# A change to a kernel

A Trainium2 kernel in raw Bass. Each change is traced through the code before it is run; then its result is given, and at the end why.

## The inputs

From the reference program:

~~~python
kernel_name = 'mk_xattn_ffn_d2_seqx_r8_a98c64'
~~~

The reference program's inputs, by name, type and shape:

~~~text
x: float32 [4, 256, 256]
ctx_1024: float32 [4, 256, 128]
L0_xattn_in_proj_w: float32 [256, 128]
L0_xattn_conv_w: float32 [256, 4]
L0_xattn_conv_b: float32 [256]
L0_xattn_x_proj_w: float32 [40, 256]
L0_xattn_dt_proj_w: float32 [256, 8]
L0_xattn_dt_proj_b: float32 [256]
L0_xattn_A_log: float32 [256, 16]
L0_xattn_D: float32 [256]
L0_ffn_norm1_w: float32 [256]
L0_ffn_norm2_w: float32 [256]
L0_ffn_wq: float32 [256, 2048]
L0_ffn_wk: float32 [256, 512]
L0_ffn_wv: float32 [256, 512]
L0_ffn_wo: float32 [2048, 256]
L0_ffn_gate_w: float32 [256, 8]
L0_ffn_w1: float32 [8, 256, 512]
L0_ffn_w3: float32 [8, 256, 512]
L0_ffn_w2: float32 [8, 512, 256]
L1_xattn_Wq: float32 [128, 128]
L1_xattn_bq: float32 [128]
L1_xattn_Wk: float32 [128, 128]
L1_xattn_bk: float32 [128]
L1_ffn_gate_w: float32 [1024, 256]
L1_ffn_gate_b: float32 [1024]
L1_ffn_val_w: float32 [1024, 256]
L1_ffn_val_b: float32 [1024]
L1_ffn_out_w: float32 [256, 1024]
L1_ffn_out_b: float32 [256]
~~~

## The kernel

This version passes the check below. Parts that the changes do not touch are left out, as marked.

~~~python
import math
from contextlib import ExitStack
import numpy as np
import concourse.bass as bass
from concourse import mybir
F32 = mybir.dt.float32
F32R = mybir.dt.float32r
BF16 = mybir.dt.bfloat16
U32 = mybir.dt.uint32
ALU = mybir.AluOpType
ACT = mybir.ActivationFunctionType
AX = mybir.AxisListType.X
P = 128
B, S, D, C = 4, 256, 256, 128
T = B * S
NT = T // P
KD = D // P
DI, NS, DC, DR = 256, 16, 4, 8
EH = DI // P
H, KV, HD = 16, 4, 128
NP = H // 2
E, F = 8, 512
FT = F // P
HID = 4 * D
HT = HID // P
EPS = 1e-5
ROUND = 1.5 * 2.0 ** 23
MASKED = -2.0e38
SM = 1.0 / math.sqrt(HD)
WE = KD * F * 2 + FT * D
COLS = dict(conv_w=(0, EH * DC), conv_b=(8, EH), dt_b=(10, EH), D=(12, EH), A_log=(14, EH * NS),
            norm1=(46, KD), norm2=(48, KD), bq=(50, 1), bk=(51, 1))
NCOLS = 60
def counts(*names):
    return {name: n + 1 for n, name in enumerate(names)}
FILLS = 13
ROPE_FILL = [1, 2, 3, 4, 7, 8, 9, 10, 11, 12]
ROPE_BANK = [0, 0, 0, 1, 0, 0, 0, 0, 0, 0]
HC = [(h, c) for h in range(2) for c in range(2)]
PE_M = counts(*[("x", h, c) for h, c in HC], *[("qk1", j, c) for j, c in HC], ("absw",), ("bc", 0), ("bc", 1), ("dt", 0), ("dt", 1),
              *[("energy", b) for b in range(B)], *[("delta", h, c) for h, c in HC],
              *[("p1T", b) for b in range(B)], *[("yT", b) for b in range(B)])
ACT_M = counts(("sqrt",), *[("x", h, c) for h, c in HC], *[("qk1", j, c) for j, c in HC],
               *[("absw", i) for i in range(3)], ("u", 0), ("u", 1), ("z",), ("dt", 0), ("dt", 1), ("A",), ("A_neg",),
               *[("p1", t) for t in range(NT)], ("abs", 0), ("abs", 1), ("exp", 0), ("exp", 1), ("ln", 0), ("ln", 1),
               *[("p1T", b) for b in range(B)])
DVE_M = counts(("stats",), ("aggr",), ("var",), ("rstd",), ("ln_z",), *[("tap", h, k) for h in range(EH) for k in range(DC)],
               ("diag", 0), ("diag", 1), ("gam",), ("gam_r",),
               ("part1",), ("rest1",), ("part2",), ("rest2",), ("part3",),
               ("max1",), ("neg1",), ("inv1",), ("norm1",),
               *[(n, h) for h in range(EH) for n in ("one_t", "err_t", "relu", "sum", "delta", "du")],
               *[("y", h, c) for h, c in HC], *[("x1", b) for b in range(B)])
PE_X = counts(("xT", 0), ("xT", 1), ("logits",))
ACT_X = counts(*[("square", t) for t in range(6)], ("root", 0), ("hi", 0, 0), ("hi", 0, 1), ("square", 6), ("square", 7),
               ("root", 1), ("hi", 1, 0), ("hi", 1, 1), ("exp",))
DVE_X = counts(("gw_hi",), ("gw_lo",), ("var", 0), ("inv", 0), ("scaled", 0), ("lo", 0, 0), ("lo", 0, 1),
               ("var", 1), ("inv", 1), ("scaled", 1), ("lo", 1, 0), ("lo", 1, 1), ("logits",), ("top",), ("top_i",), ("top_f",),
               ("hot", 0), ("hot", 1), ("gap",), ("sum",), ("first",), ("second",), ("weighed", 0), ("weighed", 1), ("route",))
POOL_M = counts(("pads",), ("decay",), ("ones",))
def program(nc, x, ctxT, w_inT, xprojT, dt_wT, cols, wq, wk, wv, wo, gate_w, experts, wqk1,
            gate1T, val1T, out1T, gate1_b, val1_b, out1_b, ident, ident_bf, mask_bf, bc_rows, cos, sin, out):
    ctx = ExitStack()
    with ctx:
        def sb(name, shape, dt=F32, stack=ctx):
            return stack.enter_context(nc.sbuf_tensor(name, shape, dt))
        def sem(name):
            return ctx.enter_context(nc.semaphore(name))
        x_tok = sb("x_tok", [P, NT, D])
        x_hat = sb("x_hat", [P, NT, D])
# ... lines 70 to 80 left out
        sd = sb("sd", [P, NT])
        rstd = sb("rstd", [P, NT])
        rr = sb("rr", [P, NT])
        var = sb("var", [P, NT])
# ... lines 85 to 124 left out
        wo_s = sb("wo_s", [P, H, D], stack=late)
# ... lines 126 to 134 left out
        oT = sb("oT", [P, NP, 2, S], stack=late)
# ... lines 136 to 142 left out
        xt = sb("xt", [P, NT, D], stack=moe)
        xt_hi = sb("xt_hi", [P, KD, T], F32R, stack=moe)
        xt_lo = sb("xt_lo", [P, KD, T], F32R, stack=moe)
# ... lines 146 to 160 left out
        gate_a = sb("gate_a", [P, 2, 512], stack=moe)
        prod = sb("prod", [P, 2, 512], stack=moe)
        h_lo = sb("h_lo", [P, 2, FT, 512], F32R, stack=moe)
        moe.close()
        w_raw, w_hi, w_lo = (w_raw0, w_raw1), (w_hi0, w_hi1), (w_lo0, w_lo1)
# ... lines 166 to 182 left out
        ps = ctx.enter_context(nc.psum_tensor("ps", [P, 8, 512], F32))
        def c_of(name, i=0):
            a = COLS[name][0] + i
            return col[:, a:a + 1]
# ... lines 187 to 194 left out
        a_xn, a_fill, a_free, a_xfree, a_rope, a_s, a_rmax, a_max, a_exp, a_inv, a_norm, a_pT_ps, a_pT, a_o_ps, a_o, a_wo, a_h = (
            sem(n) for n in ("a_xn", "a_fill", "a_free", "a_xfree", "a_rope", "a_s", "a_rmax", "a_max", "a_exp", "a_inv",
                             "a_norm", "a_pT_ps", "a_pT", "a_o_ps", "a_o", "a_wo", "a_h"))
        q_t1, q_t2, q_w = sem("q_t1"), sem("q_t2"), sem("q_w")
        m_dve, m_act, m_pe = sem("m_dve"), sem("m_act"), sem("m_pe")
        e_whi, e_wlo, e_used, e_h1, e_h3, e_silu, e_prod, e_hhi, e_hlo, e_out, e_acc = (
            sem(n) for n in ("e_whi", "e_wlo", "e_used", "e_h1", "e_h3", "e_silu", "e_prod", "e_hhi", "e_hlo", "e_out", "e_acc"))
# ... lines 202 to 209 left out
        def bank(n, a=0, b=512):
            return ps[:, n, a:b]
        def ps_b(n):
            return ps[:, n, :].bitcast(BF16)
# ... lines 214 to 243 left out
        def _(pool):
# ... lines 245 to 247 left out
            def weigh(n, k, first):
                for h in range(EH):
                    pool.wait_ge(dve_state, n * 2 + (h + 1))
                    pool.wait_ge(act_c, n + 1)
                    if not first:
                        pool.wait_ge(pe_y, n * 2 + (h - 1))
                    pool.tensor_tensor(weighed[:, h, :], state[:, 2 * k + h, :], c_row[:, k, :], ALU.mult)\
                        .then_inc(pool_w, 1)
# ... lines 256 to 260 left out
            def divide(b, p):
                pool.wait_ge(a_inv, b * NP + (p + 1))
                for q, (lo, hi) in enumerate(((0, P), (P, 3 * P))):
                    part = probs[:, p % 2, :, lo:hi]
                    last = pool.tensor_tensor(
                        part, part, row_inv[:, p % 2, 2 * q:2 * q + 2].unsqueeze(2).to_broadcast([P, 2, hi - lo]), ALU.mult)
                last.then_inc(a_norm, 1)
            def batch(b, more):
                for p in range(NP):
                    if p + 1 < NP:
                        divide(b, p + 1)
                if more:
                    divide(b + 1, 0)
# ... lines 274 to 277 left out
            def split(j, k):
                pool.wait_ge(ld_w[k], j * 16 + 16)
                pool.wait_ge(e_used, j * 2 + (k + 1))
                pool.tensor_tensor(w_hi[k][:], w_raw[k][:], ones[:, 0:1].to_broadcast([P, WE]), ALU.mult).then_inc(e_whi, 1)
                pool.wait_ge(e_whi, j * 2 + (k + 1))
                pool.tensor_tensor(w_lo[k][:], w_raw[k][:], w_hi[k][:].bitcast(F32), ALU.subtract).then_inc(e_wlo, 1)
# ... lines 284 to 288 left out
            with pool.Fori(1, E // 2) as j:
                split(j, 0)
                split(j, 1)
            def tile(n, k):
                pool.wait_ge(f_val, n + 1)
                pool.tensor_tensor(val_f[:, k, :], val_f[:, k, :], bias_s[:, 1, :], ALU.add).then_inc(f_biased, 1)
                pool.wait_ge(f_biased, n + 1)
                pool.wait_ge(f_silu, n + 1)
                pool.tensor_tensor(hid_f[:, k, :], gate_f[:, k, :], val_f[:, k, :], ALU.mult).then_inc(f_hid, 1)
# ... lines 298 to 301 left out
        def _(act):
            act.wait_ge(dve_m, DVE_M[("var",)])
            act.activation(sd[:], var[:], ACT.Sqrt).then_inc(act_m, 1)
            act.wait_ge(ld_ctx, 48)
            for h, c in HC:
                act.wait_ge(pe_m, PE_M[("x", h, c)])
                act.activation(pre[:, h, 2 * c:2 * c + 2, DC - 1:], bank(2 * h + c).rearrange("p (b s) -> p b s", s=S),
                               ACT.Copy).then_inc(act_m, 1)
            for j, c in HC:
                act.wait_ge(pe_m, PE_M[("qk1", j, c)])
                act.activation(weighed[:, j, 512 * c:512 * c + 512], bank(4 + 2 * j + c), ACT.Identity,
                               bias=c_of("bq", j)).then_inc(act_m, 1)
            act.wait_ge(ld_l1, 48)
            for i in range(3):
# ... lines 316 to 319 left out
            for h in range(EH):
                act.wait_ge(dve_m, DVE_M[("tap", h, DC - 1)])
                act.activation(u[:, h, :], drive[:, h, :], ACT.Silu, bias=c_of("conv_b", h)).then_inc(act_m, 1)
            act.wait_ge(dve_m, DVE_M[("ln_z",)])
            act.activation(z[:], z[:], ACT.Silu).then_inc(act_m, 1)
            for c in range(2):
                act.wait_ge(pe_m, PE_M[("dt", c)])
                act.activation(dt_lo[:, 512 * c:512 * c + 512], ps[0:DR, 2 + c, :], ACT.Copy).then_inc(act_m, 1)
            a0 = COLS["A_log"][0]
            act.activation(A_neg[:], col[:, a0:a0 + EH * NS], ACT.Exp).then_inc(act_m, 1)
            act.wait_ge(act_m, ACT_M[("A",)])
            act.activation(A_neg[:], A_neg[:], ACT.Copy, scale=-1.0).then_inc(act_m, 1)
            act.wait_ge(dve_m, DVE_M[("neg1",)])
            for t in range(NT):
# ... lines 334 to 336 left out
            for h in range(EH):
                act.wait_ge(pe_m, PE_M[("delta", h, 1)])
                act.activation(state[:, 2 + h, :], ps[:, 2 * h:2 * h + 2, :].rearrange("p c t -> p (c t)"), ACT.Abs,
                               bias=c_of("dt_b", h)).then_inc(act_m, 1)
            for h in range(EH):
                act.wait_ge(act_m, ACT_M[("abs", h)])
                act.activation(state[:, h, :], state[:, 2 + h, :], ACT.Exp, scale=-1.0).then_inc(act_m, 1)
            for h in range(EH):
                act.wait_ge(act_m, ACT_M[("exp", h)])
                act.activation(state[:, 2 + h, :], state[:, h, :], ACT.Ln, bias=1.0).then_inc(act_m, 1)
            for b in range(B):
                act.wait_ge(pe_m, PE_M[("p1T", b)])
                act.activation(att1[:, :, b, :], bank(4 + b).rearrange("p (h m) -> p h m", h=2), ACT.Copy).then_inc(act_m, 1)
            def scan(n, k, first):
                act.wait_ge(pe_b, n + 1)
                if not first:
                    act.wait_ge(dve_drive, n * 2 - 2)
                act.activation(b_row[:, k, :], ps[:, 0:2, :].rearrange("p c t -> p (c t)"), ACT.Copy).then_inc(act_b, 1)
                for h in range(EH):
                    if h:
# ... lines 357 to 371 left out
            for i in range(2):
                act.wait_ge(ln_dve, [3, 7][i])
                act.activation(sd[:], var[:], ACT.Sqrt).then_inc(ln_act, 1)
            def transposed(b):
                act.wait_ge(a_fill, b * FILLS + 1)
                for kd in range(KD):
                    last = act.activation(xnT[:, kd, :], bank(0, kd * S, kd * S + S), ACT.Copy, scale=c_of("norm1", kd))
                last.then_inc(a_xfree, 1)
            def values(b):
                for t in range(2):
                    act.wait_ge(a_fill, b * FILLS + (6 + t))
                    act.activation(v_s[:, t, :], bank(t), ACT.Copy).then_inc(a_xfree, 1)
            def exps(b, p):
                act.wait_ge(a_max, b * NP + (p + 1))
                for q, (lo, hi) in enumerate(((0, P), (P, 3 * P))):
                    for m in range(2):
                        i = 2 * q + m
                        last = act.activation(probs[:, p % 2, m, lo:hi], bank(1 + 2 * (p % 2) + m, lo, hi), ACT.Exp, scale=SM,
                                              bias=neg_max[:, p % 2, i:i + 1], accum_out=row_sum[:, p % 2, i:i + 1])
                last.then_inc(a_exp, 1)
            def squares(tiles, first):
                if first:
                    act.wait_ge(a_fill, B * FILLS)
                    act.wait_ge(a_h, B)
                for t in tiles:
                    act.activation(xt[:, t, :], x_hat[:, t, :], ACT.Square, accum_out=var[:, t:t + 1]).then_inc(m_act, 1)
            def high(c):
                for kd in range(KD):
                    act.activation(xt_hi[:, kd, c * 512:c * 512 + 512], bank(4 * c + kd), ACT.Copy, scale=c_of("norm2", kd))\
                        .then_inc(m_act, 1)
            def batch(b, more):
                for p in range(NP):
                    act.wait_ge(a_pT_ps, b * NP + (p + 1))
                    act.activation(probsT[:, p % 2, :], ps[:, 5:7, :].rearrange("p c t -> p (c t)")[:, 0:768], ACT.Copy)\
                        .then_inc(a_pT, 1)
                    act.wait_ge(a_o_ps, b * NP + (p + 1))
                    act.activation(oT[:, p, :, :].rearrange("p a s -> p (a s)"), bank(7), ACT.Copy).then_inc(a_o, 1)
                    if p + 2 < NP:
                        exps(b, p + 2)
                    if p == 5 and more:
                        transposed(b + 1)
                    if p > 5 and not more:
                        squares(range(3 * (p - 6), 3 * (p - 6) + 3), p == 6)
                if more:
                    values(b + 1)
                    exps(b + 1, 0)
                    exps(b + 1, 1)
            transposed(0)
            values(0)
            exps(0, 0)
            exps(0, 1)
            with act.Fori(0, B - 1) as b:
                batch(b, True)
            batch(B - 1, False)
            act.wait_ge(m_dve, DVE_X[("var", 0)])
            act.activation(sd[:, 0:6], var[:, 0:6], ACT.Sqrt).then_inc(m_act, 1)
            act.wait_ge(m_pe, PE_X[("xT", 0)])
            high(0)
            act.wait_ge(a_h, B + 1)
            squares((6, 7), False)
            act.wait_ge(m_dve, DVE_X[("var", 1)])
            act.activation(sd[:, 6:8], var[:, 6:8], ACT.Sqrt).then_inc(m_act, 1)
            def expert(j, k, first=False):
                for g in range(8):
                    n = j * 16 + (8 * k + g)
                    act.wait_ge(e_h1, n + 1)
                    act.wait_ge(e_prod, n + 1)
                    act.activation(gate_a[:, g % 2, :], bank(2 * (g % 2)), ACT.Silu).then_inc(e_silu, 1)
                    if first and g == 1:
                        act.wait_ge(m_pe, PE_X[("xT", 1)])
                        high(1)
                if first:
                    act.wait_ge(m_dve, DVE_X[("gap",)])
                    act.activation(prob[:, 1, :], prob[:, 0, :], ACT.Exp).then_inc(m_act, 1)
            expert(0, 0, True)
            expert(0, 1)
            with act.Fori(1, E // 2) as j:
                expert(j, 0)
                expert(j, 1)
            act.wait_ge(t_dve, 3)
            act.activation(sd[:], var[:], ACT.Sqrt).then_inc(t_act, 1)
            for i in range(4):
                act.wait_ge(t_pe, i + 1)
                act.activation(x3T[:, i // 2, i % 2 * 512:i % 2 * 512 + 512], bank(i), ACT.Copy).then_inc(t_act, 1)
            act.wait_ge(t_dve, 13)
            act.activation(sd[:], var[:], ACT.Sqrt).then_inc(t_act, 1)
            def turned_x(n, k):
                act.wait_ge(f_xT, n + 1)
                act.activation(xqT[:, k, :, :], ps_b(4)[:, 0:D].rearrange("p (a t) -> p a t", a=KD), ACT.Copy).then_inc(f_xTs, 1)
            def front(n, k, ahead):
                act.wait_ge(f_gv, n * 2 + 2)
                act.activation(val_f[:, k, :], ps[:, 2:4, :].rearrange("p c t -> p (c t)"), ACT.Copy, scale=g_x[:, k, 4:5])\
                    .then_inc(f_val, 1)
                act.wait_ge(f_gate, n + 1)
                act.activation(gate_f[:, k, :], gate_f[:, k, :], ACT.Silu).then_inc(f_silu, 1)
                if ahead:
                    turned_x(n + 2, k)
            def back(n, k):
                act.wait_ge(f_hscale, n + 1)
                act.activation(hid_r[:, k, :], hid_f[:, k, :], ACT.Identity, scale=g_h[:, k, 2:3], bias=round_s[:]).then_inc(f_hround, 1)
                act.wait_ge(f_hT, n + 1)
                act.activation(hqT[:, k, :, :], ps_b(5).rearrange("p (a t) -> p a t", a=HT), ACT.Copy).then_inc(f_hTs, 1)
            turned_x(0, 0)
            turned_x(1, 1)
# ... lines 476 to 488 left out
        def _(pe):
            def mm(dst, lhsT, rhs, start=True, stop=True):
                return pe.matmul(dst, lhsT, rhs, start=start, stop=stop, skip_group_check=True)
            def mm3(dst, left, right, start, stop):
                (a_hi, a_lo), (b_hi, b_lo) = left, right
                mm(dst, a_lo, b_hi, start, False)
                mm(dst, a_hi, b_lo, False, False)
                return mm(dst, a_hi, b_hi, False, stop)
            pe.wait_ge(ld_ctx, 48)
            for h, c in HC:
                mm(bank(2 * h + c), w_in_s[:, h * P:(h + 1) * P], ctx_s[:, c * 512:c * 512 + 512]).then_inc(pe_m, 1)
            pe.wait_ge(ld_small, 7 * 16)
            for j, c in HC:
                mm(bank(4 + 2 * j + c), wqk1_s[:, j, :], ctx_s[:, c * 512:c * 512 + 512]).then_inc(pe_m, 1)
            pe.wait_ge(act_m, ACT_M[("absw", 2)])
            pe.wait_ge(pool_m, POOL_M[("ones",)])
            mm(bank(0, 0, 3), ones[:], gam_p[:]).then_inc(pe_m, 1)
            pe.wait_ge(act_m, ACT_M[("u", 1)])
            pe.wait_ge(dve_m, DVE_M[("gam",)])
# ... lines 508 to 520 left out
            for h, c in HC:
                mm(bank(2 * h + c), dt_w_s[:, h * P:(h + 1) * P], dt_lo[:, c * 512:c * 512 + 512]).then_inc(pe_m, 1)
            pe.wait_ge(dve_m, DVE_M[("norm1",)])
            for b in range(B):
# ... lines 525 to 529 left out
            def rows(n):
                pe.wait_ge(act_b, n)
                for c in range(2):
                    last = mm(bank(c), rows_s[:, bass.ds(n, 1)].to_broadcast([96, P]), bc_parts[:, c * 512:c * 512 + 512])
                last.then_inc(pe_b, 1)
                pe.wait_ge(act_c, n)
                for c in range(2):
                    last = mm(bank(2 + c), rows_s[:, bass.ds(n + NS, 1)].to_broadcast([96, P]), bc_parts[:, c * 512:c * 512 + 512])
                last.then_inc(pe_c, 1)
            def sums(n, stop):
                for h in range(EH):
                    pe.wait_ge(pool_w, n * 2 + (h + 1))
                    for c in range(2):
                        last = mm(bank(4 + 2 * h + c), ident_s[:], weighed[:, h, c * 512:c * 512 + 512], False, stop)
                    last.then_inc(pe_y, 1)
# ... lines 545 to 566 left out
            def transposed(b):
                pe.wait_ge(a_free, b * 10 + 1)
                pe.wait_ge(a_xn, b * 2 + 2)
                for kd in range(KD):
                    for t in range(2):
                        last = pe.transpose(bank(0, kd * S + t * P, kd * S + t * P + P), xn[:, t, kd * P:kd * P + P], ident_s[:])
                last.then_inc(a_fill, 1)
            def heads(b, i):
                if i == 0 or i == 4:
                    pe.wait_ge(a_xfree, b * 3 + (1 if i == 0 else 2))
                elif i == 3:
                    pe.wait_ge(a_exp, b * NP + 1)
                else:
                    pe.wait_ge(a_free, b * 10 + (i + 1))
                w, pair = (wk_s, i) if i < 2 else (wq_s, i - 2)
                for m in range(2):
                    for kd in range(KD):
                        a = (2 * pair + m) * HD
                        last = mm(bank(ROPE_BANK[i], m * S, m * S + S), w[:, kd, a:a + HD], xnT[:, kd, :], kd == 0, kd == KD - 1)
                last.then_inc(a_fill, 1)
            def values(b, t):
                pe.wait_ge(a_free, b * 10 + (4 + t))
                for kd in range(KD):
                    last = mm(bank(t), xnT[:, kd, t * P:t * P + P], wv_s[:, kd, :], kd == 0, kd == KD - 1)
                last.then_inc(a_fill, 1)
            def scores(b, p):
                pe.wait_ge(a_rope, b * 10 + (p + 5))
                pe.wait_ge(a_exp, b * NP + (p + 1))
                if p == 0:
                    pe.wait_ge(a_xfree, b * 3 + 3)
                for m in range(2):
                    s_ps = 1 + 2 * (p % 2) + m
                    key = kT[:, p // 4, p // 2 % 2, :]
                    mm(bank(s_ps, 0, P), qT[:, p, m, 0:P], key[:, 0:P], True, False)
                    mm(bank(s_ps, 0, P), ident_b[:], mask_s[:], False, True)
                    mm(bank(s_ps, P, 3 * P), qT[:, p, m, P:S], key, True, False)
                    last = mm(bank(s_ps, 2 * P, 3 * P), ident_b[:], mask_s[:], False, True)
                last.then_inc(a_s, 1)
            def turn_probabilities(b, p):
                pe.wait_ge(a_norm, b * NP + (p + 3))
                pe.wait_ge(a_pT, b * NP + (p + 1))
                if p == 0:
                    pe.wait_ge(a_h, b + 1)
                for m in range(2):
                    pe.transpose(bank(5, m * S, m * S + P), probs[:, p % 2, m, 0:P], ident_s[:])
                    pe.transpose(bank(5, m * S + P, m * S + S), probs[:, p % 2, m, P:2 * P], ident_s[:])
                    last = pe.transpose(bank(6, m * P, m * P + P), probs[:, p % 2, m, 2 * P:3 * P], ident_s[:])
                last.then_inc(a_pT_ps, 1)
            def sums_of_values(b, p):
                pe.wait_ge(a_pT, b * NP + (p + 2))
                pe.wait_ge(a_o, b * NP + (p + 1))
                kv = p // 2
                mm(bank(7), v_s[:, 0, kv * HD:(kv + 1) * HD], probsT[:, p % 2, 0:512], True, False)
                mm(bank(7).rearrange("p (m q) -> p m q", m=2)[:, :, P:S], v_s[:, 1, kv * HD:(kv + 1) * HD],
                   probsT[:, p % 2, 512:768].rearrange("p (m q) -> p m q", m=2), False, True).then_inc(a_o_ps, 1)
            def project_out(t):
                for h in range(H):
                    last = mm(bank(6, t * D, t * D + D), oT[:, h // 2, h % 2, t * P:t * P + P], wo_s[:, h, :], h == 0, h == H - 1)
                return last
            def turn_input(tiles):
                for tile in tiles:
                    for kd in range(KD):
                        last = pe.transpose(bank(4 * (tile // 4) + kd, tile % 4 * P, tile % 4 * P + P), xt[:, tile, kd * P:kd * P + P],
                                            ident_s[:])
                if tile % 4 == 3:
                    last.then_inc(m_pe, 1)
            def batch(b, more):
                for p in range(NP):
                    if p < 5:
                        heads(b, 5 + p)
                    turn_probabilities(b, p)
                    if p + 2 < NP:
                        scores(b, p + 2)
                    if p > 5 and more:
                        heads(b + 1, p - 6)
                    sums_of_values(b, p)
                    if p == 5 and more:
                        transposed(b + 1)
                if more:
                    heads(b + 1, 2)
                    heads(b + 1, 3)
                pe.wait_ge(a_o, b * NP + (NP + 1))
                project_out(0)
                if not more:
                    pe.wait_ge(m_dve, DVE_X[("scaled", 0)])
                    pe.wait_ge(a_exp, B * NP + 2)
                    turn_input(range(4))
                    turn_input(range(4, 6))
                if more:
                    values(b + 1, 0)
                    values(b + 1, 1)
                    heads(b + 1, 4)
                    scores(b + 1, 0)
                    scores(b + 1, 1)
                project_out(1).then_inc(a_wo, 1)
            transposed(0)
            for i in range(4):
                heads(0, i)
            values(0, 0)
            values(0, 1)
            heads(0, 4)
            scores(0, 0)
            scores(0, 1)
            pe.wait_ge(ld_wo, 16)
            with pe.Fori(0, B - 1) as b:
                batch(b, True)
            batch(B - 1, False)
            def expert(j, k, first=False):
                pe.wait_ge(e_wlo, j * 2 + (k + 1))
                for g in range(8):
                    c, ft = g // 4, g % 4
                    n = j * 16 + (8 * k + g)
                    if first and g == 2:
                        pe.wait_ge(m_dve, DVE_X[("scaled", 1)])
                        turn_input((6, 7))
                    if first and g % 4 == 0:
                        pe.wait_ge(m_dve, DVE_X[("lo", c, 1)])
                    for i, (free, done) in enumerate(((e_silu, e_h1), (e_prod, e_h3))):
                        pe.wait_ge(free, n + 1)
                        for kd in range(KD):
                            a = (i * KD + kd) * F + ft * P
                            last = mm3(bank(2 * (g % 2) + i), (w_hi[k][:, a:a + P], w_lo[k][:, a:a + P]),
                                       (xt_hi[:, kd, c * 512:c * 512 + 512], xt_lo[:, kd, c * 512:c * 512 + 512]),
                                       kd == 0, kd == KD - 1)
                        last.then_inc(done, 1)
                    if first and g == 4:
                        for t in range(NT):
                            for kd in range(KD):
                                last = mm3(bank(7, t * E, t * E + E), (xt_hi[:, kd, t * P:t * P + P], xt_lo[:, kd, t * P:t * P + P]),
                                           (gw_hi[:, kd, :], gw_lo[:, kd, :]), kd == 0, kd == KD - 1)
                        last.then_inc(m_pe, 1)
                for c in range(2):
                    pe.wait_ge(e_hlo, j * 16 + (8 * k + 4 * c + 4))
                    for t in range(4):
                        for ft in range(FT):
                            a = 2 * KD * F + ft * D
                            last = mm3(bank(4 + 2 * c + t // 2, t % 2 * D, t % 2 * D + D),
                                       (h_hi[:, c, ft, t * P:t * P + P], h_lo[:, c, ft, t * P:t * P + P]),
                                       (w_hi[k][:, a:a + D], w_lo[k][:, a:a + D]), ft == 0, ft == FT - 1)
                        if t % 2:
                            last.then_inc(e_used if (c, t) == (1, 3) else e_out, 1)
            expert(0, 0, True)
            expert(0, 1)
# ... lines 710 to 725 left out
            def turn_x(n, k):
                pe.wait_ge(f_ready, n + 1)
                for kd in range(KD):
                    last = pe.transpose(ps_b(4)[:, kd * P:kd * P + P], xq[:, k, kd * P:kd * P + P], ident_b[:])
                last.then_inc(f_xT, 1)
            def widen(n, k, first):
                pe.wait_ge(f_xTs, n + 1)
                for i, read in enumerate((f_gate, f_val)):
                    if not first:
                        pe.wait_ge(read, n)
                    for c in range(2):
                        for kd in range(KD):
                            a = kd * HID + c * 512
                            last = mm(bank(2 * i + c), xqT[:, k, kd, :], l1_q[:, i, a:a + 512], kd == 0, kd == KD - 1)
                    last.then_inc(f_gv, 1)
            def front(n, k, ahead1, ahead2):
                if ahead1:
                    widen(n + 1, 1 - k, False)
                if ahead2:
                    turn_x(n + 2, k)
            def back(n, k, first):
                pe.wait_ge(f_hq, n + 1)
                for i in range(HT):
                    last = pe.transpose(ps_b(5)[:, i * P:i * P + P], hq[:, k, i * P:i * P + P], ident_b[:])
                last.then_inc(f_hT, 1)
                pe.wait_ge(f_hTs, n + 1)
                if not first:
                    pe.wait_ge(f_sum, n)
                for i in range(HT):
                    last = mm(bank(6, 0, D), hqT[:, k, i, :], l1_q[:, 2, i * D:i * D + D], i == 0, i == HT - 1)
                last.then_inc(f_y, 1)
# ... lines 757 to 772 left out
        def _(dve):
            def statistics(done, base):
                for t in range(NT):
                    last = dve.bn_stats(stats[:, t, :], x_tok[:, t, :])
                last.then_inc(done, 1)
                dve.wait_ge(done, base + 1)
                for t in range(NT):
                    last = dve.bn_aggr(mv[:, t, :], stats[:, t, :])
                last.then_inc(done, 1)
                dve.wait_ge(done, base + 2)
                dve.tensor_scalar(var[:], mv[:, :, 1], EPS, None, ALU.add).then_inc(done, 1)
            dve.wait_ge(ld_x, 16)
            statistics(dve_m, 0)
            dve.wait_ge(act_m, ACT_M[("sqrt",)])
            dve.reciprocal(rstd[:], sd[:]).then_inc(dve_m, 1)
            dve.wait_ge(dve_m, DVE_M[("rstd",)])
            for t in range(NT):
# ... lines 790 to 806 left out
                dve.tensor_scalar(diag_D[:, h, :], ident_s[:], c_of("D", h), None, ALU.mult).then_inc(dve_m, 1)
# ... lines 808 to 836 left out
            for h in range(EH):
# ... lines 838 to 847 left out
                dve.wait_ge(dve_m, DVE_M[("relu", h)])
                dve.tensor_tensor(relu, relu, state[:, 2 + h, :], ALU.add).then_inc(dve_m, 1)
                dve.wait_ge(dve_m, DVE_M[("sum", h)])
                dve.tensor_tensor(d_h, relu, one_t, ALU.subtract).then_inc(dve_m, 1)
# ... lines 852 to 855 left out
            def scan(n, k, first):
# ... lines 857 to 861 left out
                for h in range(EH):
# ... lines 863 to 866 left out
                    dve.tensor_tensor_scan(state[:, 2 * k + h, :], decay[:, h, :, :].rearrange("p b s -> p (b s)"), drive[:, h, :],
                                           0.0, ALU.mult, ALU.add).then_inc(dve_state, 1)
            dve.wait_ge(dve_m, DVE_M[("du", 1)])
            scan(0, 0, True)
# ... lines 871 to 879 left out
            for b in range(B):
                dve.wait_ge(pe_m, PE_M[("yT", b)])
                xb = x_tok[:, 2 * b:2 * b + 2, :].rearrange("p t d -> p (t d)")
                dve.tensor_tensor(xb, bank(b), xb, ALU.add).then_inc(dve_m, 1)
            dve.wait_ge(dve_m, DVE_M[("x1", B - 1)])
            statistics(ln_dve, 0)
            dve.wait_ge(ln_act, 1)
            dve.reciprocal(rstd[:], sd[:]).then_inc(ln_dve, 1)
            dve.wait_ge(ln_dve, 4)
            for t in range(NT):
# ... lines 890 to 893 left out
            dve.wait_ge(ln_dve, 6)
            dve.tensor_scalar(var[:], rr[:], EPS, None, ALU.add).then_inc(ln_dve, 1)
            dve.wait_ge(ln_act, 2)
            dve.reciprocal(rr[:], sd[:]).then_inc(ln_dve, 1)
            dve.wait_ge(ln_dve, 8)
            for s, n in ((a_free, 1), (a_rope, 2), (a_exp, 2), (a_norm, 2), (a_pT, 1), (a_o, 1), (a_h, 1), (e_used, 2),
# ... lines 900 to 902 left out
            def normed(b, first):
                if not first:
                    dve.wait_ge(a_fill, b * FILLS + (1 - FILLS))
                for t in range(2):
                    dve.tensor_scalar(xn[:, t, :], x_hat[:, bass.ds(b * 2 + t, 1), :].rearrange("p a d -> p (a d)"),
                                      rr[:, bass.ds(b * 2 + t, 1)], None, ALU.mult).then_inc(a_xn, 1)
            def rope(b, i):
                dve.wait_ge(a_fill, b * FILLS + (ROPE_FILL[i] + 1))
                dve.wait_ge(a_rope, b * 10 + (i + 1))
                src = bank(ROPE_BANK[i]).rearrange("p (m s) -> p m s", m=2)
                ra = rope_a[:, i % 2, :].rearrange("p (m s) -> p m s", m=2)
                rb = rope_b[:, i % 2, :].rearrange("p (m s) -> p m s", m=2)
                h = HD // 2
                dve.tensor_tensor(ra, src, cos_s[:].unsqueeze(1).to_broadcast([P, 2, S]), ALU.mult)
                dve.tensor_tensor(rb[0:h], src[h:P], sin_s[h:P, :].unsqueeze(1).to_broadcast([h, 2, S]), ALU.mult)
                dve.tensor_tensor(rb[h:P], src[0:h], sin_s[0:h, :].unsqueeze(1).to_broadcast([h, 2, S]), ALU.mult)\
                    .then_inc(a_free, 1)
                dve.wait_ge(a_free, b * 10 + (i + 2))
                dst = kT[:, i, :, :] if i < 2 else qT[:, i - 2, :, :]
                dve.tensor_tensor(dst.rearrange("p a s -> p (a s)"), rope_a[:, i % 2, :], rope_b[:, i % 2, :], ALU.add)\
                    .then_inc(a_rope, 1)
            def maxima(b, p):
                dve.wait_ge(a_s, b * NP + (p + 1))
                s2 = ps[:, 1 + 2 * (p % 2):3 + 2 * (p % 2), :]
                dve.tensor_reduce(row_max[:, p % 2, 0:2], s2[:, :, 0:P], AX, ALU.max)
                dve.tensor_reduce(row_max[:, p % 2, 2:4], s2[:, :, P:3 * P], AX, ALU.max).then_inc(a_rmax, 1)
                dve.wait_ge(a_rmax, b * NP + (p + 1))
                dve.tensor_scalar(neg_max[:, p % 2, :], row_max[:, p % 2, :], -SM, None, ALU.mult).then_inc(a_max, 1)
            def inverse(b, p):
                dve.wait_ge(a_exp, b * NP + (p + 3))
                dve.wait_ge(a_norm, b * NP + (p + 1))
                dve.reciprocal(row_inv[:, p % 2, :], row_sum[:, p % 2, :]).then_inc(a_inv, 1)
            def ternary(b):
                for i in range(3):
                    n = b * 3 + (i + 1)
                    quarter = bass.ds(b * 512, 512)
                    dve.tensor_scalar(l1_t[:, 0, :], l1_raw[:, i, quarter], gam_r[:, i:i + 1], ROUND, ALU.mult, ALU.add)\
                        .then_inc(q_t1, 1)
                    dve.wait_ge(q_t1, n)
                    dve.tensor_scalar(l1_t[:, 1, :], l1_t[:, 0, :], ROUND, 1.0, ALU.subtract, ALU.min).then_inc(q_t2, 1)
                    dve.wait_ge(q_t2, n)
                    dve.tensor_scalar(l1_q[:, i, quarter], l1_t[:, 1, :], -1.0, None, ALU.max).then_inc(q_w, 1)
                    dve.wait_ge(q_w, n)
            def input_scale(i):
                lo, hi = ((0, 6), (6, NT))[i]
                dve.wait_ge(m_act, ACT_X[("square", hi - 1)])
                dve.tensor_scalar(var[:, lo:hi], var[:, lo:hi], 1.0 / D, EPS, ALU.mult, ALU.add).then_inc(m_dve, 1)
                dve.wait_ge(m_act, ACT_X[("root", i)])
                dve.reciprocal(rr[:, lo:hi], sd[:, lo:hi]).then_inc(m_dve, 1)
                dve.wait_ge(m_dve, DVE_X[("inv", i)])
                for t in range(lo, hi):
                    last = dve.tensor_scalar(xt[:, t, :], x_hat[:, t, :], rr[:, t:t + 1], None, ALU.mult)
                last.then_inc(m_dve, 1)
            def input_low(c):
                for kd in range(KD):
                    dve.wait_ge(m_act, ACT_X[("hi", c, kd)])
                    dve.scalar_tensor_tensor(out=xt_lo[:, kd, c * 512:c * 512 + 512], in0=bank(4 * c + kd), scalar=c_of("norm2", kd),
                                             in1=xt_hi[:, kd, c * 512:c * 512 + 512].bitcast(F32), op0=ALU.mult, op1=ALU.subtract)\
                        .then_inc(m_dve, 1)
            def batch(b, more):
                for p in range(NP):
                    if p < 5:
                        rope(b, 5 + p)
                    if p + 1 < NP:
                        inverse(b, p + 1)
                    if p + 2 < NP:
                        maxima(b, p + 2)
                    if p > 5 and more:
                        rope(b + 1, p - 6)
                    if p == 3 and more:
                        normed(b + 1, False)
                if more:
                    rope(b + 1, 2)
                    rope(b + 1, 3)
                    rope(b + 1, 4)
                    maxima(b + 1, 0)
                    maxima(b + 1, 1)
                    inverse(b + 1, 0)
                    ternary(b + 1)
                else:
                    input_scale(0)
                    input_low(0)
                dve.wait_ge(a_wo, b + 1)
                xb = x_hat[:, bass.ds(b * 2, 2), :].rearrange("p t d -> p (t d)")
                dve.tensor_tensor(xb, bank(6), xb, ALU.add).then_inc(a_h, 1)
            normed(0, True)
            for i in range(5):
                rope(0, i)
            maxima(0, 0)
            maxima(0, 1)
            inverse(0, 0)
            ternary(0)
            dve.wait_ge(ld_gw, 16)
            dve.tensor_copy(gw_hi[:], gw_s[:]).then_inc(m_dve, 1)
            dve.wait_ge(m_dve, DVE_X[("gw_hi",)])
            dve.tensor_tensor(gw_lo[:], gw_s[:], gw_hi[:].bitcast(F32), ALU.subtract).then_inc(m_dve, 1)
            with dve.Fori(0, B - 1) as b:
                batch(b, True)
            batch(B - 1, False)
            input_scale(1)
            def choose():
                dve.wait_ge(m_dve, DVE_X[("logits",)])
                for t in range(NT):
                    last = dve.max(top[:, t, :], logits[:, t, :])
                last.then_inc(m_dve, 1)
                dve.wait_ge(m_dve, DVE_X[("top",)])
                for t in range(NT):
                    last = dve.max_index(top_i[:, t, :], top[:, t, :], logits[:, t, :])
                last.then_inc(m_dve, 1)
                dve.wait_ge(m_dve, DVE_X[("top_i",)])
                dve.tensor_copy(top_f[:], top_i[:]).then_inc(m_dve, 1)
                dve.wait_ge(m_dve, DVE_X[("top_f",)])
                lane_b = col[:, NCOLS - E:NCOLS].unsqueeze(1).to_broadcast([P, NT, E])
                for i in range(2):
                    dve.tensor_tensor(hot[:, i, :, :], top_f[:, :, i:i + 1].to_broadcast([P, NT, E]), lane_b, ALU.is_equal)\
                        .then_inc(m_dve, 1)
                dve.wait_ge(m_dve, DVE_X[("hot", 1)])
                dve.tensor_tensor(prob[:, 0, :], top[:, :, 1], top[:, :, 0], ALU.subtract).then_inc(m_dve, 1)
                dve.wait_ge(m_act, ACT_X[("exp",)])
                dve.tensor_scalar(prob[:, 2, :], prob[:, 1, :], 1.0, None, ALU.add).then_inc(m_dve, 1)
                dve.wait_ge(m_dve, DVE_X[("sum",)])
                dve.reciprocal(prob[:, 2, :], prob[:, 2, :]).then_inc(m_dve, 1)
                dve.wait_ge(m_dve, DVE_X[("first",)])
                dve.tensor_tensor(prob[:, 3, :], prob[:, 1, :], prob[:, 2, :], ALU.mult).then_inc(m_dve, 1)
                dve.wait_ge(m_dve, DVE_X[("second",)])
                for i in range(2):
                    dve.tensor_tensor(hot[:, i, :, :], hot[:, i, :, :], prob[:, 2 + i, :].unsqueeze(2).to_broadcast([P, NT, E]),
                                      ALU.mult).then_inc(m_dve, 1)
                dve.wait_ge(m_dve, DVE_X[("weighed", 1)])
                dve.tensor_tensor(route[:], hot[:, 0, :, :], hot[:, 1, :, :], ALU.add).then_inc(m_dve, 1)
                dve.wait_ge(m_dve, DVE_X[("route",)])
            def expert(j, k, first=False):
                for g in range(8):
                    c, ft = g // 4, g % 4
                    n = j * 16 + (8 * k + g)
                    dve.wait_ge(e_silu, n + 3)
                    dve.wait_ge(e_h3, n + 1)
                    dve.tensor_tensor(prod[:, g % 2, :], gate_a[:, g % 2, :], bank(2 * (g % 2) + 1), ALU.mult)\
                        .then_inc(e_prod, 1)
                    dve.wait_ge(e_prod, n + 3)
                    dve.tensor_copy(h_hi[:, c, ft, :], prod[:, g % 2, :]).then_inc(e_hhi, 1)
                    dve.wait_ge(e_hhi, n + 1)
                    dve.tensor_tensor(h_lo[:, c, ft, :], prod[:, g % 2, :], h_hi[:, c, ft, :].bitcast(F32), ALU.subtract)\
                        .then_inc(e_hlo, 1)
                    if first and g == 1:
                        input_low(1)
                    if first and g == 5:
                        dve.wait_ge(m_pe, PE_X[("logits",)])
                        dve.tensor_copy(logits[:].rearrange("p t e -> p (t e)"), bank(7, 0, NT * E)).then_inc(m_dve, 1)
                if first:
                    choose()
                    dve.wait_ge(e_base, 1)
                for t in range(NT):
                    if t == NT - 2:
                        dve.wait_ge(e_used, j * 2 + (k + 3))
                    elif t % 2 == 0:
                        dve.wait_ge(e_out, j * 6 + (3 * k + t // 2 + 1))
                    dve.scalar_tensor_tensor(out=x_tok[:, t, :], in0=bank(4 + t // 2, t % 2 * D, t % 2 * D + D),
                                             scalar=route[:, t, bass.ds(j * 2 + k, 1)], in1=x_tok[:, t, :],
                                             op0=ALU.mult, op1=ALU.add).then_inc(e_acc, 1)
            expert(0, 0, True)
            expert(0, 1)
# ... lines 1065 to 1069 left out
            dve.wait_ge(t_act, 1)
            dve.reciprocal(rstd[:], sd[:]).then_inc(t_dve, 1)
            dve.wait_ge(t_dve, 4)
            for t in range(NT):
# ... lines 1074 to 1077 left out
            for b in range(B):
                dve.wait_ge(t_pe, 5 + b)
                xb = x_tok[:, 2 * b:2 * b + 2, :].rearrange("p t d -> p (t d)")
                dve.tensor_tensor(xb, bank(4 + b), xb, ALU.add).then_inc(t_dve, 1)
            dve.wait_ge(t_dve, 10)
            statistics(t_dve, 10)
            dve.wait_ge(t_act, 6)
            dve.reciprocal(rstd[:], sd[:]).then_inc(t_dve, 1)
            dve.wait_ge(t_dve, 14)
            def largest(n, k, src, g, done):
                dve.tensor_reduce(g[:, 0:1], src, AX, ALU.max, apply_absolute_value=True).then_inc(done, 1)
                dve.wait_ge(done, n * 3 + 1)
                dve.tensor_scalar(g[:, 0:1], g[:, 0:1], 1e-5, None, ALU.max).then_inc(done, 1)
                dve.wait_ge(done, n * 3 + 2)
                dve.reciprocal(g[:, 1:2], g[:, 0:1]).then_inc(done, 1)
                dve.wait_ge(done, n * 3 + 3)
            def quantise_x(n, k, first):
# ... lines 1095 to 1106 left out
                dve.wait_ge(f_xscale, n + 1)
                dve.tensor_scalar(xq_f[:, k, :], x_n[:, k, :], g[:, 2:3], ROUND, ALU.mult, ALU.add).then_inc(f_xround, 1)
                dve.wait_ge(f_xround, n + 1)
                dve.tensor_scalar(xq[:, k, :], xq_f[:, k, :], ROUND, None, ALU.subtract).then_inc(f_ready, 1)
            def add_y(n, k):
                xb = x_tok[:, bass.ds(n, 1), :].rearrange("p a d -> p (a d)")
                dve.wait_ge(f_y, n + 1)
                dve.scalar_tensor_tensor(out=y_f[:, k, :], in0=bank(6, 0, D), scalar=g_h[:, k, 3:4], in1=bias_o[:],
                                         op0=ALU.mult, op1=ALU.add).then_inc(f_sum, 1)
                dve.wait_ge(f_sum, n + 1)
                dve.tensor_tensor(xb, xb, y_f[:, k, :], ALU.add).then_inc(f_done, 1)
            def front(n, k, ahead):
                dve.wait_ge(f_gv, n * 2 + 1)
                dve.scalar_tensor_tensor(out=gate_f[:, k, :], in0=ps[:, 0:2, :].rearrange("p c t -> p (c t)"),
                                         scalar=g_x[:, k, 3:4], in1=bias_s[:, 0, :], op0=ALU.mult, op1=ALU.add).then_inc(f_gate, 1)
                if ahead:
                    quantise_x(n + 2, k, False)
            def back(n, k):
                g = g_h[:, k, :]
                dve.wait_ge(f_hid, n + 1)
                largest(n, k, hid_f[:, k, :], g, f_hmax)
                dve.tensor_scalar(g[:, 2:3], g[:, 1:2], 127.0, None, ALU.mult).then_inc(f_hscale, 1)
                dve.tensor_scalar(g[:, 3:4], g[:, 0:1], gam[:, 2:3], 1.0 / 127.0, ALU.mult, ALU.mult)
                dve.wait_ge(f_hround, n + 1)
                dve.tensor_scalar(hq[:, k, :], hid_r[:, k, :], ROUND, None, ALU.subtract).then_inc(f_hq, 1)
# ... lines 1132 to 1151 left out
def _columns(w, parts):
    return w.reshape(parts, P, -1).transpose(1, 0, 2)
def kernel(**inputs):
# ... lines 1155 to 1160 left out
    def put(name, v):
        lo, n = COLS[name]
        cols[:, lo:lo + n] = v.reshape(P, n)
# ... lines 1164 to 1197 left out
    args = {n[3:]: nc.dram_tensor(n, v.shape, mybir.dt.from_np(v.dtype), kind="ExternalInput").ap() for n, v in arrays.items()}
    out = nc.dram_tensor("out_x", (P, NT, D), F32, kind="ExternalOutput").ap()
# ... lines 1200 to 1203 left out
~~~

## The check

Each version is built for the chip and then run in the instruction-level simulator with its race detector on. The run must end, and the outputs must be finite and agree with the reference within bounds. A version can fail by a data race, a semaphore race, a deadlock, NaN or inf, wrong values, a read of memory that it has not written, or a refusal by the build. The simulator fills memory that was never written with NaN and refuses most reads of bytes that still belong to an earlier tile. The race detector takes semaphore waits and drains, with what follows from them, as order. Queue order serves between TensorE's matmuls and transposes, except in the row-tile case below; on another engine it does not order a compute instruction's write after an earlier compute instruction's read, whatever the distance. It also counts as data races, when nothing orders them, two engines on one PSUM bank and 32-partition quadrant, reads included; two matmuls from different row tiles of one tiling mode into one bank and quadrant; and two Pool instructions in which different Q7 cores both read or both write the same 16 partitions, the cores being counted from each operand's start partition. A wait on an engine's compute instruction covers its earlier compute instructions. Most reads of SBUF or PSUM bytes last written under another tensor's name are refused, padding included.

## Change 1, to the kernel above

~~~diff
--- before.py
+++ after.py
@@ -35,6 +35,7 @@
     return {name: n + 1 for n, name in enumerate(names)}
 FILLS = 13
 ROPE_FILL = [1, 2, 3, 4, 7, 8, 9, 10, 11, 12]
+X_BANK = ((2, 3), (4, 5))
 ROPE_BANK = [0, 0, 0, 1, 0, 0, 0, 0, 0, 0]
 HC = [(h, c) for h in range(2) for c in range(2)]
 PE_M = counts(*[("x", h, c) for h, c in HC], *[("qk1", j, c) for j, c in HC], ("absw",), ("bc", 0), ("bc", 1), ("dt", 0), ("dt", 1),
@@ -397,7 +398,7 @@
                     act.activation(xt[:, t, :], x_hat[:, t, :], ACT.Square, accum_out=var[:, t:t + 1]).then_inc(m_act, 1)
             def high(c):
                 for kd in range(KD):
-                    act.activation(xt_hi[:, kd, c * 512:c * 512 + 512], bank(4 * c + kd), ACT.Copy, scale=c_of("norm2", kd))\
+                    act.activation(xt_hi[:, kd, c * 512:c * 512 + 512], bank(X_BANK[c][kd]), ACT.Copy, scale=c_of("norm2", kd))\
                         .then_inc(m_act, 1)
             def batch(b, more):
                 for p in range(NP):
@@ -410,8 +411,11 @@
                         exps(b, p + 2)
                     if p == 5 and more:
                         transposed(b + 1)
-                    if p > 5 and not more:
-                        squares(range(3 * (p - 6), 3 * (p - 6) + 3), p == 6)
+                    if p in (5, 6) and not more:
+                        squares(range(3 * (p - 5), 3 * (p - 5) + 3), p == 5)
+                    if p == 6 and not more:
+                        act.wait_ge(m_dve, DVE_X[("var", 0)])
+                        act.activation(sd[:, 0:6], var[:, 0:6], ACT.Sqrt).then_inc(m_act, 1)
                 if more:
                     values(b + 1)
                     exps(b + 1, 0)
@@ -423,8 +427,6 @@
             with act.Fori(0, B - 1) as b:
                 batch(b, True)
             batch(B - 1, False)
-            act.wait_ge(m_dve, DVE_X[("var", 0)])
-            act.activation(sd[:, 0:6], var[:, 0:6], ACT.Sqrt).then_inc(m_act, 1)
             act.wait_ge(m_pe, PE_X[("xT", 0)])
             high(0)
             act.wait_ge(a_h, B + 1)
@@ -436,7 +438,7 @@
                     n = j * 16 + (8 * k + g)
                     act.wait_ge(e_h1, n + 1)
                     act.wait_ge(e_prod, n + 1)
-                    act.activation(gate_a[:, g % 2, :], bank(2 * (g % 2)), ACT.Silu).then_inc(e_silu, 1)
+                    act.activation(gate_a[:, g % 2, :], bank(2 - 2 * (g % 2)), ACT.Silu).then_inc(e_silu, 1)
                     if first and g == 1:
                         act.wait_ge(m_pe, PE_X[("xT", 1)])
                         high(1)
@@ -619,14 +621,23 @@
                 mm(bank(7), v_s[:, 0, kv * HD:(kv + 1) * HD], probsT[:, p % 2, 0:512], True, False)
                 mm(bank(7).rearrange("p (m q) -> p m q", m=2)[:, :, P:S], v_s[:, 1, kv * HD:(kv + 1) * HD],
                    probsT[:, p % 2, 512:768].rearrange("p (m q) -> p m q", m=2), False, True).then_inc(a_o_ps, 1)
-            def project_out(t):
-                for h in range(H):
-                    last = mm(bank(6, t * D, t * D + D), oT[:, h // 2, h % 2, t * P:t * P + P], wo_s[:, h, :], h == 0, h == H - 1)
+            def project_out(t, into=6, heads=range(H)):
+                for h in heads:
+                    last = mm(bank(into, t * D, t * D + D), oT[:, h // 2, h % 2, t * P:t * P + P], wo_s[:, h, :],
+                              h == 0, h == H - 1)
                 return last
+            def project_early(steps):
+                for t, h in steps:
+                    pe.wait_ge(a_o, (B - 1) * NP + (h // 2 + 3))
+                    if (t, h) == (0, 0):
+                        pe.wait_ge(a_free, B * 10 + 1)
+                    elif (t, h) == (1, 0):
+                        pe.wait_ge(a_exp, B * NP + 1)
+                    project_out(t, t, range(h, h + 4))
             def turn_input(tiles):
                 for tile in tiles:
                     for kd in range(KD):
-                        last = pe.transpose(bank(4 * (tile // 4) + kd, tile % 4 * P, tile % 4 * P + P), xt[:, tile, kd * P:kd * P + P],
+                        last = pe.transpose(bank(X_BANK[tile // 4][kd], tile % 4 * P, tile % 4 * P + P), xt[:, tile, kd * P:kd * P + P],
                                             ident_s[:])
                 if tile % 4 == 3:
                     last.then_inc(m_pe, 1)
@@ -634,11 +645,15 @@
                 for p in range(NP):
                     if p < 5:
                         heads(b, 5 + p)
+                    if not more:
+                        project_early({5: [(0, 0)], 6: [(0, 4)], 7: [(1, 4), (0, 8)]}.get(p, []))
                     turn_probabilities(b, p)
                     if p + 2 < NP:
                         scores(b, p + 2)
                     if p > 5 and more:
                         heads(b + 1, p - 6)
+                    if not more:
+                        project_early({6: [(1, 0)], 7: [(1, 8)]}.get(p, []))
                     sums_of_values(b, p)
                     if p == 5 and more:
                         transposed(b + 1)
@@ -646,8 +661,10 @@
                     heads(b + 1, 2)
                     heads(b + 1, 3)
                 pe.wait_ge(a_o, b * NP + (NP + 1))
-                project_out(0)
-                if not more:
+                if more:
+                    project_out(0)
+                else:
+                    project_early([(0, 12)])
                     pe.wait_ge(m_dve, DVE_X[("scaled", 0)])
                     pe.wait_ge(a_exp, B * NP + 2)
                     turn_input(range(4))
@@ -658,7 +675,7 @@
                     heads(b + 1, 4)
                     scores(b + 1, 0)
                     scores(b + 1, 1)
-                project_out(1).then_inc(a_wo, 1)
+                project_out(1, *(() if more else (1, range(12, H)))).then_inc(a_wo, 1)
             transposed(0)
             for i in range(4):
                 heads(0, i)
@@ -676,6 +693,8 @@
                 for g in range(8):
                     c, ft = g // 4, g % 4
                     n = j * 16 + (8 * k + g)
+                    if first and g == 1:
+                        pe.wait_ge(a_h, B + 1)
                     if first and g == 2:
                         pe.wait_ge(m_dve, DVE_X[("scaled", 1)])
                         turn_input((6, 7))
@@ -685,7 +704,7 @@
                         pe.wait_ge(free, n + 1)
                         for kd in range(KD):
                             a = (i * KD + kd) * F + ft * P
-                            last = mm3(bank(2 * (g % 2) + i), (w_hi[k][:, a:a + P], w_lo[k][:, a:a + P]),
+                            last = mm3(bank(2 - 2 * (g % 2) + i), (w_hi[k][:, a:a + P], w_lo[k][:, a:a + P]),
                                        (xt_hi[:, kd, c * 512:c * 512 + 512], xt_lo[:, kd, c * 512:c * 512 + 512]),
                                        kd == 0, kd == KD - 1)
                         last.then_inc(done, 1)
@@ -956,7 +975,7 @@
             def input_low(c):
                 for kd in range(KD):
                     dve.wait_ge(m_act, ACT_X[("hi", c, kd)])
-                    dve.scalar_tensor_tensor(out=xt_lo[:, kd, c * 512:c * 512 + 512], in0=bank(4 * c + kd), scalar=c_of("norm2", kd),
+                    dve.scalar_tensor_tensor(out=xt_lo[:, kd, c * 512:c * 512 + 512], in0=bank(X_BANK[c][kd]), scalar=c_of("norm2", kd),
                                              in1=xt_hi[:, kd, c * 512:c * 512 + 512].bitcast(F32), op0=ALU.mult, op1=ALU.subtract)\
                         .then_inc(m_dve, 1)
             def batch(b, more):
@@ -983,8 +1002,11 @@
                     input_scale(0)
                     input_low(0)
                 dve.wait_ge(a_wo, b + 1)
-                xb = x_hat[:, bass.ds(b * 2, 2), :].rearrange("p t d -> p (t d)")
-                dve.tensor_tensor(xb, bank(6), xb, ALU.add).then_inc(a_h, 1)
+                if more:
+                    xb = x_hat[:, bass.ds(b * 2, 2), :].rearrange("p t d -> p (t d)")
+                    dve.tensor_tensor(xb, bank(6), xb, ALU.add).then_inc(a_h, 1)
+                else:
+                    dve.tensor_tensor(x_hat[:, NT - 2:NT, :], ps[:, 0:2, 0:D], x_hat[:, NT - 2:NT, :], ALU.add).then_inc(a_h, 1)
             normed(0, True)
             for i in range(5):
                 rope(0, i)
@@ -1037,7 +1059,7 @@
                     n = j * 16 + (8 * k + g)
                     dve.wait_ge(e_silu, n + 3)
                     dve.wait_ge(e_h3, n + 1)
-                    dve.tensor_tensor(prod[:, g % 2, :], gate_a[:, g % 2, :], bank(2 * (g % 2) + 1), ALU.mult)\
+                    dve.tensor_tensor(prod[:, g % 2, :], gate_a[:, g % 2, :], bank(3 - 2 * (g % 2)), ALU.mult)\
                         .then_inc(e_prod, 1)
                     dve.wait_ge(e_prod, n + 3)
                     dve.tensor_copy(h_hi[:, c, ft, :], prod[:, g % 2, :]).then_inc(e_hhi, 1)
~~~

### Trace

1. The hunks in order.
 - `X_BANK = ((2, 3), (4, 5))` is a new host constant.
 - ACT `high(c)` reads `bank(X_BANK[c][kd])` in place of `bank(4 * c + kd)`.
 - ACT `batch`: squares move to p = 5 and 6, and the `sd[:, 0:6]` root moves inside p = 6 (xt, var, sd, m_act).
 - ACT, PE and DVE `expert`: bank pairs swap, so even g uses 2,3 and odd g uses 0,1.
 - PE `project_out(t, into, heads)` and `project_early`: last-batch output projection goes to banks 0 and 1, with waits on a_o, a_free and a_exp.
 - PE `turn_input` uses X_BANK.
 - PE `batch` spreads the early steps over p = 5..7 and the end; `expert` gains `pe.wait_ge(a_h, B + 1)` at g = 1.
 - DVE `input_low` uses X_BANK; the last batch's residual add reads `ps[:, 0:2, 0:D]` into x_hat tiles 6,7.

2. Are the oT heads ready for each early step? a_o starts at 1 and gains one per pair, so pair p of batch 3 brings it to 26 + p. `pe.wait_ge(a_o, (B - 1) * NP + (h // 2 + 3))` gives 27 for h = 0 (pairs 0,1 done), 29 for h = 4 (pairs 2,3), 31 for h = 8 (pairs 4,5) and 33 for h = 12 (pairs 6,7). Heads h..h+3 live in pairs h/2 and h/2+1, so the counts fit. For t = 1, h = 12 there is no new wait, but the earlier `pe.wait_ge(a_o, b * NP + (NP + 1))` is 33.

3. Does any step wait on something behind it? At PE p = 7, (0, 8) wants 31, which is the a_o increment of pair 5, fed by `sums_of_values(3, 5)` two trips earlier. (0, 12) wants 33 after `sums_of_values(3, 7)`. Neither waits forward.

4. Is bank 0 free at (0, 0)? Last head group i = 9 is written at p = 4 and read by rope 9. a_free starts at 1 and gets 10 ropes per batch: 41 = `B * 10 + 1`. The wait covers the read.

5. Is bank 1 free at (1, 0)? In batch 3 scores 6 write banks 1,2 and scores 7 write banks 3,4. a_exp starts at 2, and exps(3, 6) brings it to 2 + 24 + 7 = 33 = `B * NP + 1`. maxima(3, 6) precedes exps(3, 6) through a_max. That exp is issued at ACT p = 4, ahead of PE's p = 6 need, so there is neither a collision nor a cycle.

6. Accumulation flags. (t, 0) carries start at h == 0 and only there; order for t = 1 is (1,0) at p = 6, then (1,4) and (1,8) at p = 7, then 12..15. No other start hits banks 0 or 1 in between. `turn_probabilities` writes 5,6 and `sums_of_values` writes 7. The sums accumulate properly, each in its own bank.

7. Which columns do they land in? `bank(into, t * D, t * D + D)` keeps the old column offset. With D = 256:
 - t = 0, into = 0: bank 0, columns 0..255.
 - t = 1, into = 1: bank 1, columns 256..511.
 The call `project_out(t, t, range(h, h + 4))` and the final `project_out(1, *(1, range(12, H)))` both give this.
 The reader is `ps[:, 0:2, 0:D]`: bank 0 columns 0..255 and bank 1 columns 0..255. For bank 1 the halves do not meet. Could anything else put the result in bank 1 columns 0..255? The last printed writer there is scores(3, 6) with m = 0, covering columns 0..383: `mm(bank(s_ps, 0, P), ...)` and `mm(bank(s_ps, P, 3 * P), ...)`. Bank 1's start matmul clears bits over the bank but not data, as the Trainium skill's PSUM page says, so columns 0..255 still hold raw masked scores. They are written and readable, not NaN. Tile 7 of x_hat (last 128 tokens of batch 3) therefore receives scores instead of its attention projection.

8. Does a race come before it? The read is ordered by `dve.wait_ge(a_wo, b + 1)` = 4, after the last PE matmul. PE odd-g writes to banks 0,1 wait for `a_h >= 5`; a_h starts at 1 and gains 4. That closes the bank reuse.

9. turn_input: tiles 0..3 go to banks 2,3 after a_exp >= 34, i.e. exps(3, 7) done, so 2, 3 and 4 are free. Bank 5's last reader is the probsT copy of pair 7, which lies before the a_o = 33 increment on ACT. Expert g = 0 writes banks 2,3 after `("lo", 0, 1)`, and lo follows hi. Tiles 6,7 enter banks 4,5 at g = 2; g = 4 waits `("lo", 1, 1)`. The outputs into banks 4..7 follow that.

10. Moved squares: p = 5 does tiles 0..2 and p = 6 tiles 3..5, after a_fill >= 52 (last fill is heads 9 at p = 4) and a_h >= 4. m_act order stays squares 0..5 then root, as in ACT_X. At ACT p = 6 the root waits on DVE's var 0; DVE first needs inverse(3, 7): a_exp >= 34 came at ACT p = 5, and a_norm >= 32 needs divide(3, 5) only. DVE then sees square 5 and writes var, so no cycle. xt might share bytes with attention buffers still live at p = 7. The placement lines are left out, and scores 7 are already covered by a_o_ps of p = 5. This stays open but unproved.

11. Expert swap: PE, ACT and DVE agree: gate in `2 - 2 * (g % 2)`, value in `3 - 2 * (g % 2)`. The e_silu and e_prod counts still protect parity g - 2.

12. New add operands: [P, 2, 256] with one PSUM input on DVE is legal, and shapes match x_hat[:, 6:8, :].

13. Weighing: the column mismatch of step 7 is met on every schedule. It puts finite attention scores into the residual of 128 tokens, which feed routing, experts and output. A race through unseen xt placement is only possible. The forecast is finite, wrong outputs.

Verdict before the run: it gives wrong values (chance of passing: 3 in 100).

### Result

The version produced NaN or inf.

~~~text
NonfiniteError: dt.float32@x_hat_set+1792:[[2048, 128], [1, 256]]_acted has 8128 nonfinite elements, 24.8046875%
~~~

## Trying a fix

Step 7 found this. Offset 1792 is 7 * 256, x_hat tile 7, likely seen by its Square. The stale scores in bank 1 columns 0..127 hold 128 * 127 / 2 = 8128 masked entries; (-2.0e38)² overflows. The projection must land in the columns read.

~~~diff
--- before.py
+++ after.py
@@ -623,6 +623,7 @@
                    probsT[:, p % 2, 512:768].rearrange("p (m q) -> p m q", m=2), False, True).then_inc(a_o_ps, 1)
             def project_out(t, into=6, heads=range(H)):
+                a = t * D if into == 6 else 0
                 for h in heads:
-                    last = mm(bank(into, t * D, t * D + D), oT[:, h // 2, h % 2, t * P:t * P + P], wo_s[:, h, :],
+                    last = mm(bank(into, a, a + D), oT[:, h // 2, h % 2, t * P:t * P + P], wo_s[:, h, :],
                               h == 0, h == H - 1)
                 return last
~~~

Both last-batch sums now occupy columns 0..255 of banks 0 and 1, exactly what `ps[:, 0:2, 0:D]` reads; bank 6 keeps its two halves for looped batches. All heads of one tile share the offset, and no count or bank changes, so the existing waits still serve. The remaining risk is the earlier squares: xt's placement is not printed, and an overlap with live attention buffers could surface. The old squares already ran at p = 6, which makes that unlikely. Chance of passing: 90 in 100.

The patched version passed the check.

The run confirms that tile 7 now receives its projection; it was not run on a chip. The patch cures the fault, adds no order and gives up no part of the change. Moving the reader would also serve: a separate tile 7 add could read bank 1, columns 256..511. The pass exercised the earlier squares and swapped banks, but no hunk alone.

## Why change 1 failed

A start matmul clears the has_written bits over its bank, not the data (the Trainium skill's PSUM page), so a reader gets the new sum only in columns that the matmul wrote.

Before the change both tiles of a batch shared bank 6, at columns 0..255 and 256..511. The add read the whole bank, so `t * D` was right for writer and reader.

A chip would be harmed too (not run): by the same page unwritten bytes keep their old data and VectorE can read them.

The trace in hindsight. Step 7 reached the real cause. Its words "They are written and readable, not NaN" are true, and the leftover values are themselves finite. The false step is 13, which let the "finite attention scores" travel on to a finite, wrong output. The magnitude of the masked scores was not followed through the residual add, which keeps them finite, into the Square.

The printed code and the message decide it together. The lines that fill `mask_s` are left out; its value is taken from `MASKED = -2.0e38`, and the count of 8128 fits a causal mask. `mm(bank(s_ps, 0, P), ident_b[:], mask_s[:], False, True)` puts the mask within the columns read, and `act.activation(xt[:, t, :], x_hat[:, t, :], ACT.Square, ...)` squares tile 7 before routing or output. Squaring a magnitude above about 1.8e19 overflows fp32.

The semaphore values recounted in steps 2, 4, 5, 8, 9 and 10 agree with the code. Step 10 left the placement of `xt` open, and the patched version passed with the squares still moved.

To carry over. When a matmul result moves to another PSUM bank, compare the writer's column range with the reader's. If they differ, take the size of the leftover data, mask constants included, through the operations that consume it, past any that keeps it finite, before choosing between wrong values and inf.
